# A change to a kernel

A Trainium2 kernel in raw Bass. Each change is traced through the code before it is run; then its result is given, and at the end why.

## The inputs

From the reference program:

~~~python
kernel_name = 'mk_audio_tower_d1_tok_audfeat512_r4_f575de'
~~~

The reference program's inputs, by name, type and shape:

~~~text
x: float32 [64, 256, 128]
L0_tok_W: float32 [128, 640]
L0_tok_b: float32 [128]
L0_tok_gamma: float32 [128]
L0_tok_beta: float32 [128]
L0_attn_pos_emb: float32 [1, 511, 128]
L0_attn_Wq: float32 [128, 128]
L0_attn_bq: float32 [128]
L0_attn_Wk: float32 [128, 128]
L0_attn_bk: float32 [128]
L0_attn_Wv: float32 [128, 128]
L0_attn_bv: float32 [128]
L0_attn_Wp: float32 [128, 128]
L0_attn_bp: float32 [128]
L0_attn_Wo: float32 [128, 128]
L0_attn_bo: float32 [128]
L0_attn_pos_bias_u: float32 [8, 16]
L0_attn_pos_bias_v: float32 [8, 16]
L0_ffn_Wa: float32 [3, 160, 160]
L0_ffn_ba: float32 [3, 160]
L0_ffn_Ws: float32 [3, 160, 160]
L0_ffn_bs: float32 [3, 160]
~~~

## The kernel

This version passes the check below. Parts that the changes do not touch are left out, as marked.

~~~python
import concourse.bass as bass
from concourse import mybir
from concourse.alu_op_type import AluOpType as ALU
from contextlib import ExitStack
F32 = mybir.dt.float32
BF16 = mybir.dt.bfloat16
ACT = mybir.ActivationFunctionType
AX_X = mybir.AxisListType.X
PARTS = 128
QUERY_GROUPS, QUERY_SLOTS = (2, 0, 1, 0), (0, 1, 1, 2, 2, 3)
KEY_GROUPS, KEY_SLOTS = (0, 0, 1, 2), (0, 1, 2, 1, 2, 3)
GROUPS, SLOTS = len(QUERY_GROUPS), len(QUERY_SLOTS)
KEY_PART = tuple(KEY_GROUPS[g] for g in KEY_SLOTS)
EPS = 1e-5
def wait(engine, semaphore, value):
    if not (isinstance(value, int) and value <= 0):
        engine.wait_ge(semaphore, value)
def dram(ap, offset, pattern):
    return bass.AP(tensor=ap.tensor, offset=offset, ap=pattern)
class Shapes:
    def __init__(self, x, conv_w, pos_emb, pos_bias_u):
        self.B, self.S, self.D = x.shape
        self.CONTEXT = conv_w.shape[1] // self.D
        self.T = self.S - self.CONTEXT + 1
        self.P = pos_emb.shape[1]
        self.H, self.DK = pos_bias_u.shape
        self.TT = self.T // 2
        self.QT = self.T // 4
        self.J0 = PARTS
        self.J1 = self.T - PARTS
        self.PAIRS = self.B // 2
        self.ROW = self.B * self.T
        self.SCALE = float(self.DK) ** -0.5
        self.SC = 36
        self.SP = 16 * self.TT // self.SC
        self.VW = self.DK + 1
        self.PW = 512
        self.PROWS = SLOTS * self.DK + 3
        assert self.D == PARTS and self.H * self.DK == self.D and self.T == 252 and self.B == 64
def build(nc, x, tok_w, tok_b, tok_gamma, tok_beta, pos_emb, wq, bq, wk, bk, wv, bv, wp, bp, wo, bo, bias_u, bias_v,
          out):
    s = Shapes(x, tok_w, pos_emb, bias_u)
    scratch = {
        "q": nc.dram_tensor("scratch_q", [GROUPS * PARTS, s.ROW], BF16, kind="Internal").ap(),
        "k": nc.dram_tensor("scratch_k", [GROUPS * PARTS, s.ROW], BF16, kind="Internal").ap(),
        "p": nc.dram_tensor("scratch_p", [s.H * s.PROWS, s.PW], BF16, kind="Internal").ap(),
        "v": nc.dram_tensor("scratch_v", [s.H * PARTS, s.B * 2 * s.VW], F32, kind="Internal").ap(),
        "h": nc.dram_tensor("scratch_h", [2 * s.TT, s.B * s.D], F32, kind="Internal").ap(),
        "i": nc.dram_tensor("scratch_i", [3 * s.H, 2 * s.B * s.TT], BF16, kind="Internal").ap(),
        "o": nc.dram_tensor("scratch_o", [s.H * 2 * s.B // 16 * PARTS, 4 * s.TT], F32, kind="Internal").ap(),
    }
    with ExitStack() as ctx:
        ident = ctx.enter_context(nc.sbuf_tensor("ident", [PARTS, PARTS], F32))
        eps = ctx.enter_context(nc.sbuf_tensor("eps", [PARTS, 1], F32))
        zeros = ctx.enter_context(nc.sbuf_tensor("zeros", [PARTS, 1], F32))
        wo_sb = ctx.enter_context(nc.sbuf_tensor("wo_sb", [PARTS, s.D], F32))
        bias_stack = ctx.enter_context(nc.sbuf_tensor("bias_stack", [3, 2, 4 * s.D], BF16))
        ones_bf = ctx.enter_context(nc.sbuf_tensor("ones_bf", [3, PARTS], BF16))
        spread = ctx.enter_context(nc.sbuf_tensor("spread", [3 * s.H, PARTS], BF16))
        with ExitStack() as early:
            y = early.enter_context(nc.sbuf_tensor("y", [PARTS, s.ROW], F32))
            norm = early.enter_context(nc.sbuf_tensor("norm", [PARTS, 8], F32))
            w_qkv = early.enter_context(nc.sbuf_tensor("w_qkv", [PARTS, 3, s.D], F32))
            biases = early.enter_context(nc.sbuf_tensor("biases", [PARTS, 8], F32))
            conv_block(nc, s, x, tok_w, tok_b, tok_gamma, tok_beta, pos_emb, wq, bq, wk, bk, wv, bv, wp, bp, bias_u,
                       bias_v, wo, bo, w_qkv, biases, wo_sb, bias_stack, ones_bf, spread, ident, eps, zeros, y, norm, scratch)
            project_block(nc, s, w_qkv, biases, bias_stack, ones_bf, ident, eps, zeros, y, norm, scratch)
        attend_block(nc, s, ident, zeros, scratch)
        finish_block(nc, s, wo_sb, bias_stack, ones_bf, spread, eps, scratch, out)
def opener(nc, ctx):
    def sb(name, shape, dt=F32):
        return ctx.enter_context(nc.sbuf_tensor(name, shape, dt))
    def ps(name, shape=(PARTS, 512), dt=F32):
        return ctx.enter_context(nc.psum_tensor(name, list(shape), dt))
    def sem(name):
        return ctx.enter_context(nc.semaphore(name))
    return sb, ps, sem
def conv_block(nc, s, x, tok_w, tok_b, tok_gamma, tok_beta, pos_emb, wq, bq, wk, bk, wv, bv, wp, bp, bias_u, bias_v,
               wo, bo, w_qkv, biases, wo_sb, bias_stack, ones_bf, spread, ident, eps, zeros, y, norm, scratch):
    U = 4
    STEPS = s.PAIRS // U
    NT = 2 * s.T
    with ExitStack() as ctx:
        sb, ps, sem = opener(nc, ctx)
        w_in = sb("w_in", [PARTS, s.CONTEXT * s.D])
        w_t = sb("w_t", [PARTS, s.CONTEXT, PARTS])
        vec = sb("vec", [PARTS, 4])
        x_in = sb("x_in", [PARTS, U, 4 * s.D])
        x_t = sb("x_t", [PARTS, 2, 2 * s.S])
        stats = sb("stats", [PARTS, s.PAIRS, 6])
        mv = sb("mv", [PARTS, 5])
        wp_sb = sb("wp_sb", [PARTS, s.D])
        bias_row = sb("bias_row", [1, 2 * 4 * s.D])
        bias_parts = sb("bias_parts", [1, 3, 2 * 4 * s.D], BF16)
        spread_part = sb("spread_part", [s.H, PARTS], BF16)
        pos_in = sb("pos_in", [PARTS, 4, s.D])
        pos_t = sb("pos_t", [PARTS, s.PW])
        pos_f = sb("pos_f", [PARTS, s.PW])
        pos_r = sb("pos_r", [PARTS, s.PW])
        pos_parts = sb("pos_parts", [PARTS, 3, s.PW], BF16)
        head_mask = sb("head_mask", [PARTS, s.H])
        vu_block = sb("vu_block", [PARTS, s.H])
        c_f = sb("c_f", [s.H, s.PW])
        c_parts = sb("c_parts", [s.H, 3, s.PW], BF16)
        x_tp = [ps(f"x_tp{i}") for i in range(2)]
        y_p = [ps(f"y_p{i}") for i in range(2)]
        w_p = [ps(f"w_p{i}") for i in range(2)]
        pos_tp = ps("pos_tp")
        pos_p = ps("pos_p")
        const_set = sem("const_set")
        weights_loaded = sem("weights_loaded")
# ... lines 112 to 142 left out
        def _(sp):
# ... lines 144 to 146 left out
            def step(k):
                for u in range(U):
                    n = U * k + u
                    wait(sp, x_transposed, n - U + 1)
                    sp.dma_start(x_in[:, u, :].rearrange("p (a c) -> p a c", a=4),
                                 dram(x, 2 * s.S * s.D * n, [[s.D, PARTS], [PARTS * s.D, 4], [1, s.D]]))\
                      .then_inc(x_loaded[u], 16)
            step(0)
            for dst, w in ((w_qkv[:, 0, :], wq), (w_qkv[:, 1, :], wk), (w_qkv[:, 2, :], wv), (wp_sb[:, :], wp),
                           (wo_sb[:, :], wo)):
                sp.dma_start(dst, w).then_inc(weights_loaded, 16)
            for i, v in enumerate((bq, bk, bp)):
                sp.dma_start(biases[:, i:i + 1], v.rearrange("(p a) -> p a", a=1)).then_inc(weights_loaded, 16)
            for i, v in enumerate((bias_u, bias_v)):
                sp.dma_start(biases[:, 3 + i:4 + i], dram(v, 0, [[1, PARTS], [1, 1]])).then_inc(weights_loaded, 16)
            for i, v in enumerate((bv, bo)):
                sp.dma_start(bias_row[0:1, 4 * s.D * i:4 * s.D * (i + 1)].rearrange("p (a c) -> p a c", a=4),
                             dram(v, 0, [[s.D, 1], [0, 4], [1, s.D]])).then_inc(weights_loaded, 16)
# ... lines 165 to 172 left out
            for part in range(3):
                sp.dma_start(bias_stack[part:part + 1, :, :].rearrange("p a c -> p (a c)"), bias_parts[0:1, part, :])\
                  .then_inc(bias_stacked, 16)
                sp.dma_start(spread[s.H * part:s.H * (part + 1), :], spread_part[:, :]).then_inc(spread_placed, 16)
            sp.wait_ge(pos_cut, 2)
            for slot in range(SLOTS):
                sp.dma_start(dram(scratch["p"], s.PW * s.DK * slot,
                                  [[s.PW * s.PROWS, s.H], [s.PW, s.DK], [1, s.PW]]),
                             pos_parts[:, KEY_PART[slot], :]).then_inc(tables_stored, 16)
            for part in range(3):
                sp.dma_start(dram(scratch["p"], s.PW * (SLOTS * s.DK + part), [[s.PW * s.PROWS, s.H], [1, s.PW]]),
                             c_parts[:, part, :]).then_inc(tables_stored, 16)
            sp.wait_ge(bias_stacked, 48)
# ... lines 186 to 188 left out
        def _(pool):
            nc.gpsimd.memset(ident[:, :], 0.0).then_inc(const_set, 1)
            nc.gpsimd.memset(eps[:, :], EPS).then_inc(const_set, 1)
            nc.gpsimd.memset(zeros[:, :], 0.0).then_inc(const_set, 1)
            pool.wait_ge(const_set, 3)
            nc.gpsimd.affine_select(out=ident[:, :], in_=ident[:, :], compare_op=ALU.not_equal, fill=1.0, base=0,
                                    pattern=[[-1, PARTS]], channel_multiplier=1).then_inc(ident_ready, 1)
            pool.wait_ge(ident_ready, 1)
# ... lines 197 to 205 left out
        def _(pe):
            pe.wait_ge(ident_ready, 1)
            pe.wait_ge(w_loaded, 16)
            for tap in range(s.CONTEXT):
                last = nc.tensor.matmul(w_p[tap // 4][:, PARTS * (tap % 4):PARTS * (tap % 4 + 1)],
                                        w_in[:, PARTS * tap:PARTS * (tap + 1)], ident[:, :], start=True, stop=True,
                                        is_transpose=True)
                if tap == 3 or tap == s.CONTEXT - 1:
                    last.then_inc(w_transposed, 1)
            def transpose_x(u, k):
                n = U * k + u
                pe.wait_ge(x_loaded[u], 16 * (k + 1))
                wait(pe, x_copied, n - 1)
                for a in range(4):
                    last = nc.tensor.matmul(x_tp[u % 2][:, PARTS * a:PARTS * (a + 1)],
                                            x_in[:, u, PARTS * a:PARTS * (a + 1)], ident[:, :], start=True,
                                            stop=True, is_transpose=True)
                last.then_inc(x_transposed, 1)
            def convolve(u, n):
                wait(pe, x_copied, n + 1)
                wait(pe, y_copied, n - 1)
                src = x_t[:, u % 2, :].rearrange("p (b c) -> p b c", b=2)
                for tap in range(s.CONTEXT):
                    last = nc.tensor.matmul(y_p[u % 2][:, 0:NT], w_t[:, tap, :], src[:, :, tap:tap + s.T],
                                            start=(tap == 0), stop=(tap == s.CONTEXT - 1))
                last.then_inc(y_ready, 1)
            def step(k):
                for u in range(U):
                    transpose_x(u, k)
                    if not (isinstance(k, int) and k == 0 and u == 0):
                        convolve((u - 1) % U, U * k + u - 1)
# ... lines 237 to 239 left out
            for a in range(4):
                rows = min(PARTS, s.P - PARTS * a)
                last = nc.tensor.matmul(pos_tp[:, PARTS * a:PARTS * a + rows], pos_in[0:rows, a, :],
                                        ident[0:rows, 0:rows], start=True, stop=True, is_transpose=True)
            last.then_inc(pos_transposed, 1)
            step(1)
# ... lines 246 to 258 left out
        def _(act):
# ... lines 260 to 264 left out
            def copy_x(u, n):
                act.wait_ge(x_transposed, n + 1)
                wait(act, y_ready, n - 1)
                nc.scalar.activation(x_t[:, u % 2, :], x_tp[u % 2][:, :], ACT.Copy).then_inc(x_copied, 1)
            def copy_y(u, n):
                act.wait_ge(y_ready, n + 1)
                nc.scalar.activation(y[:, bass.ds(NT * n, NT)], y_p[u % 2][:, 0:NT], ACT.Identity,
                                     bias=vec[:, 0:1]).then_inc(y_copied, 1)
            def step(k):
                for u in range(U):
                    copy_x(u, U * k + u)
                    if not (isinstance(k, int) and k == 0 and u == 0):
                        copy_y((u - 1) % U, U * k + u - 1)
# ... lines 278 to 282 left out
            act.wait_ge(setup, 3)
            nc.scalar.activation(pos_f[:, 0:s.P], pos_p[:, 0:s.P], ACT.Identity, bias=biases[:, 2:3])\
              .then_inc(pos_biased, 1)
            with act.Fori(2, STEPS) as k:
# ... lines 287 to 289 left out
            act.wait_ge(const_set, 3)
            nc.scalar.activation(mv[:, 2:3], mv[:, 1:2], ACT.Sqrt, bias=eps[:, 0:1]).then_inc(std_ready, 1)
        @block.vector
        def _(dve):
            dve.wait_ge(weights_loaded, 192)
            nc.vector.tensor_scalar(biases[:, 5:6], biases[:, 0:1], biases[:, 3:4], s.SCALE, ALU.add, ALU.mult)\
              .then_inc(setup, 1)
            nc.vector.tensor_scalar(biases[:, 6:7], biases[:, 4:5], biases[:, 3:4], s.SCALE, ALU.subtract, ALU.mult)\
              .then_inc(setup, 1)
            nc.vector.memset(pos_f[:, s.P:s.PW], 0.0).then_inc(setup, 1)
            dve.wait_ge(setup, 3)
            dve.wait_ge(mask_set, 3)
            nc.vector.tensor_scalar(vu_block[:, :], head_mask[:, :], biases[:, 6:7], None, ALU.mult)\
              .then_inc(vu_ready, 1)
            nc.vector.memset(c_f[:, s.P:s.PW], 0.0).then_inc(setup, 1)
            dve.wait_ge(c_ready, 1)
            nc.vector.tensor_copy(c_f[:, 0:s.P], pos_tp[0:s.H, 0:s.P]).then_inc(setup, 1)
            dve.wait_ge(setup, 5)
            nc.vector.memset(ones_bf[:, :], 1.0).then_inc(setup, 1)
            dve.wait_ge(ident_ready, 1)
            nc.vector.tensor_copy(spread_part[:, :].rearrange("p (h v) -> p h v", h=s.H),
# ... lines 311 to 333 left out
            dve.wait_ge(vec_loaded, 48)
            nc.vector.tensor_tensor(norm[:, 0:1], mv[:, 4:5], vec[:, 1:2], ALU.mult).then_inc(norm_step, 1)
            dve.wait_ge(norm_step, 2)
            nc.vector.tensor_tensor(mv[:, 3:4], mv[:, 0:1], norm[:, 0:1], ALU.mult).then_inc(norm_step, 1)
            dve.wait_ge(norm_step, 3)
            nc.vector.tensor_tensor(norm[:, 1:2], vec[:, 2:3], mv[:, 3:4], ALU.subtract)
def project_block(nc, s, w_qkv, biases, bias_stack, ones_bf, ident, eps, zeros, y, norm, scratch):
    U = 4
    STEPS = s.PAIRS // U
    NT = 2 * s.T
    GB = 2 * U
    with ExitStack() as ctx:
# ... lines 346 to 384 left out
        KV_STORES = GROUPS + 1
# ... lines 386 to 388 left out
            def store_h(u, k):
                n = U * k + u
                sp.wait_ge(h_copied, n + 1)
                sp.dma_start(dram(scratch["h"], 2 * s.D * n,
                                  [[s.B * s.D, s.TT], [s.TT * s.B * s.D, 2], [1, 2 * s.D]]),
                             h_sb[:, u, :, :].rearrange("p (a b) c -> p a (b c)", a=2)).then_inc(h_stored[u], 16)
# ... lines 395 to 413 left out
            def step(k):
                for u in range(U):
                    store_h(u, k)
                if not (isinstance(k, int) and k < 2):
                    store_group(k)
# ... lines 419 to 434 left out
            def cut_keys(u, k, slot):
                n = U * k + u
                pool.wait_ge(k_biased, n + 1)
                left, zero = k_f[:, u % 2, :], zeros[:, :].to_broadcast([PARTS, NT])
                part = [k_parts[:, j, slot, NT * u:NT * (u + 1)] for j in range(3)]
                nc.gpsimd.tensor_tensor(left, left, part[0], ALU.subtract).then_inc(k_step, 1)
                pool.wait_ge(k_step, 3 * n + 1)
                nc.gpsimd.tensor_tensor(part[1], left, zero, ALU.add).then_inc(k_step, 1)
                pool.wait_ge(k_step, 3 * n + 2)
                nc.gpsimd.tensor_tensor(part[2], left, part[1], ALU.subtract).then_inc(k_step, 1)
# ... lines 445 to 454 left out
            def turn_h(u, n):
                pe.wait_ge(h_ready, n + 1)
                wait(pe, h_copied, n - 1)
                src = h_t[:, u % 2, :].rearrange("p (b a t) -> p a b t", b=2, a=2)
                for a in range(2):
                    for b in range(2):
                        c = PARTS * (2 * a + b)
                        last = nc.tensor.matmul(h_p[u % 2][0:s.TT, c:c + PARTS], src[:, a, b, :], ident[:, :],
                                                start=True, stop=True, is_transpose=True)
                last.then_inc(h_turned, 1)
            def turn_xn(u, n):
                pe.wait_ge(xn_ready, n + 1)
                wait(pe, xn_copied, n - 1)
                for a in range(2):
                    for b in range(2):
                        c = s.T * b + s.TT * a
                        last = nc.tensor.matmul(xn_p[u % 2][:, c:c + s.TT], xn[:, u % 2, 2 * a + b, :],
                                                ident[0:s.TT, 0:s.TT], start=True, stop=True, is_transpose=True)
                last.then_inc(xn_turned, 1)
# ... lines 474 to 491 left out
            def step(k):
                for u in range(U):
                    n = U * k + u
                    turn_h(u, n)
                    if not (isinstance(k, int) and n < 2):
                        turn_xn((u - 2) % U, n - 2)
                    if not (isinstance(k, int) and n < 3):
                        project((u - 3) % U, n - 3)
# ... lines 500 to 508 left out
        def _(act):
            def make_h(u, n):
                wait(act, h_turned, n - 1)
                nc.scalar.activation(h_t[:, u % 2, :], y[:, bass.ds(NT * n, NT)], ACT.Relu, bias=norm[:, 1:2],
                                     scale=norm[:, 0:1]).then_inc(h_ready, 1)
            def copy_h(u, k):
                n = U * k + u
                act.wait_ge(h_turned, n + 1)
                wait(act, h_stored[u], 16 * k)
                wait(act, xn_ready, n - U + 1)
                nc.scalar.activation(h_sb[:, u, :, :].rearrange("p a c -> p (a c)"), h_p[u % 2][0:s.TT, :], ACT.Copy)\
                  .then_inc(h_copied, 1)
            def deviation(u, n):
                act.wait_ge(moments_ready, n + 1)
                nc.scalar.activation(std[:, u, :], mv[:, u, :, 1], ACT.Sqrt, bias=eps[0:s.TT, 0:1])\
                  .then_inc(std_ready, 1)
            def copy_xn(u, n):
                act.wait_ge(xn_turned, n + 1)
                wait(act, v_projected, n - 1)
                nc.scalar.activation(xn_t[:, u % 2, :], xn_p[u % 2][:, 0:NT], ACT.Copy).then_inc(xn_copied, 1)
# ... lines 529 to 549 left out
            def step(k, slot, last=False):
                for u in range(U):
                    n = U * k + u
                    if not (last and u == U - 1):
                        make_h((u + 1) % U, n + 1)
                    copy_h(u, k)
                    if not (isinstance(k, int) and n < 1):
                        deviation((u - 1) % U, n - 1)
                    if not (isinstance(k, int) and n < 2):
                        copy_xn((u - 2) % U, n - 2)
                    if not (isinstance(k, int) and n < 3):
                        copy_qkv((u - 3) % U, k if u >= 3 else k - 1, slot if u >= 3 else 1 - slot)
# ... lines 562 to 576 left out
            def stats_of(u, n):
                dve.wait_ge(h_copied, n + 1)
                for a in range(4):
                    last = nc.vector.bn_stats(stats[:, u, a, :], h_sb[:, u, a, :])
                last.then_inc(stats_done, 1)
            def invert(u, n):
                dve.wait_ge(std_ready, n + 1)
                nc.vector.reciprocal(rstd[:, u, :], std[:, u, :]).then_inc(rstd_ready, 1)
            def moments(u):
                for a in range(4):
                    last = nc.vector.bn_aggr(mv[:, u, a, :], stats[:, u, a, :])
                last.then_inc(moments_ready, 1)
            def normalise(u, n):
                dve.wait_ge(rstd_ready, n + 1)
                wait(dve, xn_turned, n - 1)
                for a in range(4):
                    last = nc.vector.tensor_scalar(xn[:, u % 2, a, :], h_sb[:, u, a, :], mv[:, u, a, 0:1],
                                                   rstd[:, u, a:a + 1], ALU.subtract, ALU.mult)
                last.then_inc(xn_ready, 1)
# ... lines 596 to 610 left out
            def step(k, slot):
                for u in range(U):
                    n = U * k + u
                    stats_of(u, n)
                    dve.wait_ge(stats_done, n + 1)
                    if isinstance(k, int) and n < 1:
                        moments(u)
                    else:
                        invert((u - 1) % U, n - 1)
                        moments(u)
                        normalise((u - 1) % U, n - 1)
                    if not (isinstance(k, int) and n < 4):
                        cut_queries(u, k - 1, 1 - slot)
# ... lines 624 to 633 left out
def attend_block(nc, s, ident, zeros, scratch):
    UNITS = 2 * s.H
    ITERS = 4
    G = UNITS * ITERS
    IB = s.B // ITERS
    NP = IB // 2
    HALF = IB // 2
    QUAD = IB // 4
    CT = 7
    CHUNKS = s.QT // CT
    CN = CT * s.B
    STACK = SLOTS * s.DK
    CROWS = s.PROWS
    CYCLE = 2 * ITERS
    INVERTED = G - ITERS
    SC, SP = s.SC, s.SP
    WINDOWS = 4
    WW = s.QT - 1 + PARTS
    EW = 256
    AHEAD = ITERS + 1
    HEADS = (G - 1 - AHEAD) // CYCLE
    BESIDE = (((ITERS, 6),), ((ITERS, 7), (ITERS, 8)),
              ((AHEAD, 0),), ((AHEAD, 1),), ((AHEAD, 2),), ((AHEAD, 3),), ((AHEAD, 4),), ((AHEAD, 5),))
    BEFORE = 6
    EARLY = ITERS * CHUNKS + BEFORE
    assert CHUNKS == 9 and NP == len(BESIDE)
    with ExitStack() as ctx:
        sb, ps, sem = opener(nc, ctx)
        pos = sb("pos", [CROWS, WINDOWS, WW], BF16)
        q_all = sb("q_all", [CROWS, 2, s.B, s.TT], BF16)
        bd_t = sb("bd_t", [PARTS, 2, s.B, 2, s.TT])
        bd_in = sb("bd_in", [PARTS, 4, QUAD, 2, s.TT])
        ones_row = sb("ones_row", [3, s.T], BF16)
# ... lines 667 to 681 left out
        ones_set = sem("ones_set")
        ones_placed = sem("ones_placed")
# ... lines 684 to 706 left out
        def wait_copied(engine, q):
            if isinstance(q, int) and q < EARLY:
                engine.wait_ge((bd_copied, bd_copied_dve)[q % 2], q // 2 + 1)
            else:
                engine.wait_ge(bd_copied, q + 1 - EARLY // 2)
        def chunk_place(j, c):
            first = (j // 2) % 2 * s.QT + CT * c
            return bd_t[:, j // ITERS, :, j % 2, first:first + CT].rearrange("p b t -> p t b")
        def chunk_made(c):
            return bd_p[c % 3][:, 0:CN].rearrange("p (t b) -> p t b", t=CT)
        def window_rows(i):
            head, quarter, tile = i // CYCLE, (i // 2) % 4, i % 2
            first = PARTS * tile + s.T - s.QT - s.QT * quarter
            return dram(scratch["p"], head * CROWS * s.PW + first, [[s.PW, CROWS], [1, WW]])
        def query_rows(head, tile, b0):
            group = s.DK * s.ROW
            return dram(scratch["q"], head * GROUPS * group + b0 * s.T + tile * HALF * s.TT,
                        [[group, 3], [s.ROW, 2 * s.DK], [1, HALF * s.TT]])
        def key_rows(head, first, columns):
            group = s.DK * s.ROW
            return dram(scratch["k"], head * GROUPS * group + first, [[group, 2], [s.ROW, 3 * s.DK], [1, columns]])
        block = ctx.enter_context(nc.Block())
        @block.sync
        def _(sp):
            def load_position_scores(g, quarter):
                unit, b0 = g // ITERS, (g % ITERS) * IB + quarter * QUAD
                wait(sp, s_ready, NP * (g - 1) + NP // 4 * (quarter + 1))
                if quarter == 0:
                    wait_copied(sp, CHUNKS * ITERS * (unit + 1) - 1)
                sp.dma_start(bd_in[:, quarter, :, :, :].rearrange("p b j t -> p (b j t)"),
                             bd_t[:, bass.ds(unit % 2, 1), bass.ds(b0, QUAD), :, :]
                             .rearrange("p a b j t -> p (a b j t)"))\
                  .then_inc(bd_loaded[quarter], 16)
            def load_queries_keys(g, half):
                unit, head = g // ITERS, g // (2 * ITERS)
                b0 = (g % ITERS) * IB + half * HALF
                wait(sp, s_ready, NP * (g - 1) + NP // 2 * (half + 1))
                sp.dma_start(q_in[:, half, :, :].rearrange("p b t -> p (b t)"),
                             query_rows(head, unit % 2, b0))\
                  .then_inc(qk_loaded[half], 16)
                sp.dma_start(k_in[:, half, :, :].rearrange("p b t -> p (b t)"),
                             key_rows(head, b0 * s.T, HALF * s.T))\
                  .then_inc(qk_loaded[half], 16)
            def load_values(g, half):
                head = g // (2 * ITERS)
                b0 = (g % ITERS) * IB + half * HALF
                wait(sp, o_ready, NP // 2 * (g - 1) + NP // 4 * (half + 1))
                sp.dma_start(v_in[:, half, :, :, :].rearrange("p b j c -> p (b j c)"),
                             dram(scratch["v"], head * PARTS * s.B * 2 * s.VW + b0 * 2 * s.VW,
                                  [[s.B * 2 * s.VW, PARTS], [1, HALF * 2 * s.VW]])).then_inc(v_loaded[half], 16)
            def store_o(g):
                sp.wait_ge(o_copied, g + 1)
                row = IB // 4 * s.TT
                sp.dma_start(dram(scratch["o"], g * PARTS * row, [[row, PARTS], [1, row]]),
                             o_sb[:, :, :].rearrange("p m t -> p (m t)")).then_inc(o_stored, 16)
            def load_first_queries(unit):
                for b0 in range(0, s.B, HALF):
                    sp.dma_start(q_all[0:STACK, unit, b0:b0 + HALF, :].rearrange("p b t -> p (b t)"),
                                 query_rows(0, unit, b0)).then_inc(first_queries_loaded[unit], 16)
            load_first_queries(0)
            for i in range(WINDOWS):
                sp.dma_start(pos[:, i, :], window_rows(i)).then_inc(first_pos_loaded, 16)
            sp.wait_ge(ones_placed, 32)
            load_first_queries(1)
            for half in range(2):
# ... lines 772 to 778 left out
            def step(g, first=False, last=False):
                if not last:
                    load_position_scores(g + 1, 0)
                if not first:
                    load_values(g, 1)
                    store_o(g - 1)
                if not last:
                    load_position_scores(g + 1, 1)
                    load_queries_keys(g + 1, 0)
                    load_position_scores(g + 1, 2)
                    load_values(g + 1, 0)
                    load_position_scores(g + 1, 3)
                    load_queries_keys(g + 1, 1)
# ... lines 792 to 798 left out
        def _(pool):
            def load_positions(i):
                wait(pool, pos_loaded, 16 * (i - WINDOWS))
                wait(pool, bd_ready, CHUNKS * (i - WINDOWS + 1))
                pool.dma_start(pos[:, bass.ds(i % WINDOWS, 1), :].rearrange("p a c -> p (a c)"), window_rows(i))\
                  .then_inc(pos_loaded, 16)
            def load_queries(i):
                wait(pool, q_all_loaded, 32 * (i - ITERS))
                wait(pool, bd_ready, CHUNKS * ITERS * (i // ITERS))
                unit = i // ITERS + 1
                for half in range(2):
                    b0 = (i % ITERS) * IB + half * HALF
                    pool.dma_start(q_all[0:STACK, bass.ds(unit % 2, 1), bass.ds(b0, HALF), :]
                                   .rearrange("p a b t -> p (a b t)"), query_rows(unit // 2, unit % 2, b0))\
                      .then_inc(q_all_loaded, 16)
            for i in range(ITERS):
                load_positions(i + WINDOWS)
            def load_sums(g):
                pool.wait_ge(o_stored, 16 * (g + 1))
                wait(pool, inverse_ready, g)
                row = IB // 4 * s.TT
                pool.dma_start(sums[:, :], dram(scratch["o"], (g * PARTS + s.DK) * row,
                                                [[32 * row, 4], [SC, SP // 4], [1, SC]])).then_inc(sums_loaded, 16)
            def cut_inverse(g):
                pool.wait_ge(inverse_ready, g + 1)
                wait(pool, inverse_stored, 16 * g)
                zero = zeros[0:SP, :].to_broadcast([SP, SC])
                nc.gpsimd.tensor_tensor(inverse_parts[:, 0, :], inverse[:, :], zero, ALU.add).then_inc(inverse_step, 1)
                pool.wait_ge(inverse_step, 4 * g + 1)
# ... lines 828 to 834 left out
                pool.wait_ge(inverse_step, 4 * g + 4)
                pool.dma_start(dram(scratch["i"], g * SP * SC, [[SC, SP], [G * SP * SC, 3], [1, SC]]),
                               inverse_parts[:, :, :]).then_inc(inverse_stored, 16)
            def step(i):
                load_queries(i)
                load_positions(i + WINDOWS)
                if not (isinstance(i, int) and i < BEHIND + 1):
                    cut_inverse(i - BEHIND - 1)
                if not (isinstance(i, int) and i < BEHIND):
                    load_sums(i - BEHIND)
            BEHIND = ITERS + 3
# ... lines 846 to 855 left out
        def _(pe):
            pe.wait_ge(ones_placed, 32)
            pe.wait_ge(o_cleared, 1)
            def position_chunk(i, j, c):
# ... lines 860 to 863 left out
                if not (isinstance(q, int) and q < 0):
                    wait_copied(pe, q)
                unit, part = j // ITERS, (j // 2) % 2
                for t in range(CT):
                    query = CT * c + t
                    window = s.QT - 1 - query
                    last = nc.tensor.matmul(bd_p[c % 3][:, s.B * t:s.B * (t + 1)],
                                            pos[:, j % WINDOWS, window:window + PARTS],
                                            q_all[:, unit, :, part * s.QT + query], start=True, stop=True)
                last.then_inc(bd_ready, 1)
            def scores(g, p):
                half, quarter = p // (NP // 2), p // (NP // 4)
                if p % (NP // 2) == 0:
                    pe.wait_ge(qk_loaded[half], 32 * (g + 1))
                if p % (NP // 4) == 0:
                    pe.wait_ge(bd_loaded[quarter], 16 * (g + 1))
                wait(pe, exp_done, 2 * (NP * g + p - 1))
                for i in range(2):
                    b, b4 = (2 * p + i) % HALF, (2 * p + i) % QUAD
                    bank, c = s_p[p % 2], s.T * i
                    nc.tensor.matmul(bank[0:s.TT, c:c + s.J0], bd_in[:, quarter, b4, 0, :], ident[:, :], start=(i == 0),
                                     stop=False, is_transpose=True, skip_group_check=True)
                    nc.tensor.matmul(bank[0:s.TT, c + s.J0:c + s.T], bd_in[0:s.J1, quarter, b4, 1, :],
                                     ident[0:s.J1, 0:s.J1], start=False, stop=False, is_transpose=True,
                                     skip_group_check=True)
                    last = nc.tensor.matmul(bank[0:s.TT, c:c + s.T], q_in[:, half, b, :], k_in[:, half, b, :],
                                            start=False, stop=True, skip_group_check=True)
                last.then_inc(s_ready, 1)
            def turn_weights(n, p):
                pe.wait_ge(exp_done, 2 * (n + 1))
                wait(pe, e_copied, n - 1)
                for i in range(2):
                    for j in range(2):
                        c = s.T * i + s.TT * j
                        last = nc.tensor.matmul(e_p[p % 2][:, c:c + s.TT], e_sb[:, p % 2, i, PARTS * j:PARTS * (j + 1)],
                                                ident[0:s.TT, 0:s.TT], start=True, stop=True, is_transpose=True)
                last.then_inc(e_turned, 1)
            def values(n, g, p, j):
                half = p // (NP // 2)
                if j == 0:
                    if p % (NP // 2) == 0:
                        pe.wait_ge(v_loaded[half], 16 * (g + 1))
                    if p == 0:
# ... lines 907 to 916 left out
            def step(g, j, more, first=False):
                for p in range(NP):
                    scores(g, p)
                    for ahead, c in BESIDE[p]:
                        if ahead <= more:
                            position_chunk(g + ahead, (j + ahead) % CYCLE, c)
                    if p % 2 == 0 and not (first and p < 4):
                        values(NP * g + p - 4, g if p >= 4 else g - 1, (p - 4) % NP, 1)
                    if not (first and p < 1):
                        turn_weights(NP * g + p - 1, (p - 1) % NP)
                    if p % 2 and not (first and p < 3):
                        values(NP * g + p - 3, g if p >= 3 else g - 1, (p - 3) % NP, 0)
            pe.wait_ge(first_queries_loaded[0], 16 * s.B // HALF)
            pe.wait_ge(first_pos_loaded, 16 * WINDOWS)
            for i in range(ITERS):
                for c in range(CHUNKS):
                    position_chunk(i, i, c)
            pe.wait_ge(const_set, 1)
            pe.wait_ge(first_queries_loaded[1], 16 * s.B // HALF)
            for c in range(BEFORE):
                position_chunk(ITERS, ITERS, c)
            step(0, 0, AHEAD, first=True)
            with pe.Fori(0, HEADS) as head:
                for j in range(CYCLE):
                    step(head * CYCLE + 1 + j, (1 + j) % CYCLE, AHEAD)
            for g in range(HEADS * CYCLE + 1, G - ITERS):
                step(g, g % CYCLE, min(AHEAD, G - 1 - g))
            with pe.Fori(G - ITERS, G) as g:
                step(g, 0, 0)
            turn_weights(NP * G - 1, NP - 1)
            values(NP * G - 4, G - 1, NP - 4, 1)
            values(NP * G - 2, G - 1, NP - 2, 0)
            values(NP * G - 2, G - 1, NP - 2, 1)
        @block.scalar
        def _(act):
            def copy_chunk(i, j, c, g):
                if c == 0:
                    for quarter in range(4):
                        act.wait_ge(bd_loaded[quarter], 16 * (g + 1))
                act.wait_ge(bd_ready, CHUNKS * i + c + 1)
                nc.scalar.activation(chunk_place(j, c), chunk_made(c), ACT.Copy).then_inc(bd_copied, 1)
            def exps(n, p):
                act.wait_ge(max_ready, n + 1)
                wait(act, e_turned, n - 1)
                for i in range(2):
                    nc.scalar.activation(e_sb[:, p % 2, i, 0:s.T], s_p[p % 2][0:s.TT, s.T * i:s.T * (i + 1)], ACT.Exp,
                                         bias=neg_max[:, p % 4, i:i + 1]).then_inc(exp_done, 1)
            def step(g, j, more):
                for p in range(NP):
                    for ahead, c in BESIDE[p]:
                        if ahead <= more:
                            copy_chunk(g + ahead, (j + ahead) % CYCLE, c, g)
                    exps(NP * g + p, p)
            act.wait_ge(ones_set, 1)
            for unit in range(2):
                act.dma_start(q_all[STACK:CROWS, unit, :, :].rearrange("p (c b) t -> p c (b t)", b=2),
                              ones_row[:, :].unsqueeze(1).to_broadcast([3, s.B // 2, s.T])).then_inc(ones_placed, 16)
            for q in range(0, EARLY, 2):
                act.wait_ge(bd_ready, q + 1)
                nc.scalar.activation(chunk_place(q // CHUNKS, q % CHUNKS), chunk_made(q % CHUNKS), ACT.Copy)\
                  .then_inc(bd_copied, 1)
            step(0, 0, AHEAD)
            with act.Fori(0, HEADS) as head:
                for j in range(CYCLE):
                    step(head * CYCLE + 1 + j, (1 + j) % CYCLE, AHEAD)
            for g in range(HEADS * CYCLE + 1, G - ITERS):
                step(g, g % CYCLE, min(AHEAD, G - 1 - g))
            with act.Fori(G - ITERS, G) as g:
                step(g, 0, 0)
        @block.vector
        def _(dve):
            def maxima(n, p):
                dve.wait_ge(s_ready, n + 1)
                nc.vector.tensor_reduce(neg_max[:, p % 4, :],
                                        s_p[p % 2][0:s.TT, 0:2 * s.T].rearrange("p (b t) -> p b t", b=2), AX_X,
                                        ALU.max, negate=True).then_inc(max_ready, 1)
            def copy_weights(n, g, p):
                dve.wait_ge(e_turned, n + 1)
                if not (isinstance(n, int) and n < 4):
                    dve.wait_ge(o_ready, (NP // 2) * g + p // 2 - 1)
                nc.vector.tensor_copy(e_t[:, p % 4, :], e_p[p % 2][:, 0:2 * s.T]).then_inc(e_copied, 1)
            def copy_o(g):
                dve.wait_ge(o_ready, NP // 2 * (g + 1))
                wait(dve, o_stored, 16 * g)
                nc.vector.tensor_copy(o_sb[:, :, :].rearrange("p m t -> p (m t)"), o_p[:, 0:s.TT * IB // 4])\
                  .then_inc(o_copied, 1)
            def invert_sums(g):
                dve.wait_ge(sums_loaded, 16 * (g + 1))
                wait(dve, inverse_step, 4 * g)
                nc.vector.reciprocal(inverse[:, :], sums[:, :]).then_inc(inverse_ready, 1)
            def step(g, first=False, sums=True):
                for p in range(NP):
                    if p == NP - 2 and sums and not (isinstance(g, int) and g < 3):
                        invert_sums(g - 3)
                    maxima(NP * g + p, p)
                    if p == 2 and not first:
                        copy_o(g - 1)
                    if not (first and p < 1):
                        copy_weights(NP * g + p - 1, g if p else g - 1, (p - 1) % NP)
            nc.vector.memset(ones_row[:, :], 1.0).then_inc(ones_set, 1)
            nc.vector.memset(e_sb[:, :, :, s.T:EW], 0.0).then_inc(const_set, 1)
            nc.vector.memset(o_p[:, :], 0.0).then_inc(o_cleared, 1)
# ... lines 1019 to 1027 left out
            for g in range(INVERTED + 3, G):
                step(g, sums=False)
            copy_weights(NP * G - 1, G - 1, NP - 1)
            copy_o(G - 1)
def finish_block(nc, s, wo_sb, bias_stack, ones_bf, spread, eps, scratch, out):
    U = 4
    QUARTERS = 4
    STEPS = 2 * QUARTERS
    N = STEPS * U
    TILES = 4
    NT = TILES * s.TT
    with ExitStack() as ctx:
# ... lines 1040 to 1074 left out
        def inverse_rows(k):
            return dram(scratch["i"], k * U * NT, [[STEPS * U * NT, 3 * s.H], [1, QUARTERS * U * NT]])
        block = ctx.enter_context(nc.Block())
        @block.sync
        def _(sp):
# ... lines 1080 to 1082 left out
            def load(k, u):
                n = U * k + u
                wait(sp, o_normed, n - U + 1)
                sp.dma_start(o_in[:, u, :],
                             dram(scratch["o"], k * iteration + 32 * u * row,
                                  [[STEPS * iteration, s.H], [row, s.DK], [1, row]])).then_inc(o_loaded[u], 16)
                wait(sp, r_ready, n - U + 1)
                sp.dma_start(h_in[:, u, :].rearrange("p (m c) -> p m c", m=TILES),
                             dram(scratch["h"], (k // QUARTERS * s.TT * s.B + k % QUARTERS * 16 + u) * s.D,
                                  [[s.B * s.D, s.TT], [4 * s.D, TILES], [1, s.D]])).then_inc(h_loaded[u], 16)
            load(0, 0)
            load(0, 1)
            for q in range(QUARTERS):
                g = s.H * STEPS - QUARTERS + q
                sp.dma_start(sums[:, q, :], dram(scratch["o"], g * iteration + s.DK * row,
                                                 [[32 * row, 4], [s.SC, s.SP // 4], [1, s.SC]]))\
                  .then_inc(sums_loaded, 16)
# ... lines 1100 to 1105 left out
        def _(pool):
            def add(k, u):
                n = U * k + u
                pool.wait_ge(z_ready, n + 1)
                wait(pool, out_stored[u], 16 * k)
                nc.gpsimd.tensor_tensor(out_sb[:, u, :, :], r_sb[:, u, :, :], z_sb[:, u, :, :], ALU.add)\
                  .then_inc(out_ready, 1)
            pool.wait_ge(sums_step, 5)
            for part in range(3):
                pool.dma_start(dram(scratch["i"], (part * s.H * STEPS + s.H * STEPS - QUARTERS) * U * NT,
                                    [[s.SC, s.SP], [U * NT, QUARTERS], [1, s.SC]]),
                               inverse_parts[:, part, :, :]).then_inc(inverse_stored, 16)
# ... lines 1118 to 1125 left out
        def _(pe):
            pe.wait_ge(inverse_loaded[0], 16)
            def spread_inverse(k, u):
                wait(pe, o_normed, U * k + u - U + 1)
                nc.tensor.matmul(inverse_p[u][:, 0:NT], spread[:, :], inverse[:, k, NT * u:NT * u + NT],
                                 start=True, stop=True).then_inc(inverse_ready, 1)
            def project(k, u):
                n = U * k + u
                pe.wait_ge(o_normed, n + 1)
                wait(pe, r_ready, n - U + 1)
                bank = a_p[u]
                nc.tensor.matmul(bank[0:s.TT, :], ones_bf[:, 0:s.TT], bias_stack[:, 1, :], start=True, stop=False,
                                 skip_group_check=True)
                for m in range(TILES):
                    last = nc.tensor.matmul(bank[0:s.TT, s.D * m:s.D * m + s.D], o_n[:, u, s.TT * m:s.TT * m + s.TT],
                                            wo_sb[:, :], start=False, stop=True, skip_group_check=True)
                last.then_inc(attention_ready, 1)
            def step(k, last=False):
                for u in range(U):
                    if not (last and u >= U - 2):
                        spread_inverse(k if u < 2 else k + 1, (u + 2) % U)
                    project(k, u)
# ... lines 1148 to 1157 left out
        def _(act):
            def deviation(n, u):
                act.wait_ge(moments_ready, n + 1)
                nc.scalar.activation(std[:, u, :], mv[:, u, :, 1], ACT.Sqrt, bias=eps[0:s.TT, 0:1])\
                  .then_inc(std_ready, 1)
            def normed(n, u):
                act.wait_ge(coefficients_ready, n + 1)
                wait(act, out_ready, n - 1)
                for b in range(TILES):
                    last = nc.scalar.activation(z_sb[:, u, b, :], r_sb[:, u, b, :], ACT.Identity,
                                                bias=shift[:, u, b:b + 1], scale=scale[:, u, b:b + 1])
                last.then_inc(z_ready, 1)
            def store(k, u):
                n = U * k + u
                act.wait_ge(out_ready, n + 1)
                act.dma_start(dram(out, ((k % QUARTERS * 16 + u) * s.T + k // QUARTERS * s.TT) * s.D,
                                  [[s.D, s.TT], [4 * s.T * s.D, TILES], [1, s.D]]),
                             out_sb[:, u, :, :]).then_inc(out_stored[u], 16)
            def step(k):
                for u in range(U):
                    n = U * k + u
                    deviation(n, u)
                    if not (isinstance(k, int) and u < 2):
                        normed(n - 2, (u - 2) % U)
                    if not (isinstance(k, int) and u < 3):
                        store(k if u >= 3 else k - 1, (u - 3) % U)
# ... lines 1184 to 1195 left out
            def divide(k, u):
                n = U * k + u
                dve.wait_ge(inverse_ready, n + 1)
                dve.wait_ge(o_loaded[u], 16 * (k + 1))
                wait(dve, attention_ready, n - U + 1)
                nc.vector.tensor_tensor(o_n[:, u, :], o_in[:, u, :], inverse_p[u][:, 0:NT], ALU.mult)\
                  .then_inc(o_normed, 1)
            def residual(k, u):
                n = U * k + u
                dve.wait_ge(attention_ready, n + 1)
                dve.wait_ge(h_loaded[u], 16 * (k + 1))
                wait(dve, out_ready, n - U + 1)
                nc.vector.tensor_tensor(r_sb[:, u, :, :].rearrange("p b c -> p (b c)"), a_p[u][0:s.TT, :],
                                        h_in[:, u, :], ALU.add).then_inc(r_ready, 1)
                dve.wait_ge(r_ready, n + 1)
                for b in range(TILES):
                    last = nc.vector.bn_stats(stats[:, u, b, :], r_sb[:, u, b, :])
                last.then_inc(stats_done, 1)
            def moments(u):
                for b in range(TILES):
                    last = nc.vector.bn_aggr(mv[:, u, b, :], stats[:, u, b, :])
                last.then_inc(moments_ready, 1)
            def invert(n, u):
                dve.wait_ge(std_ready, n + 1)
                nc.vector.reciprocal(scale[:, u, :], std[:, u, :]).then_inc(scale_ready, 1)
            def shift_of(n, u):
                dve.wait_ge(scale_ready, n + 1)
                nc.vector.scalar_tensor_tensor(shift[:, u, :], mv[:, u, :, 0], -1.0, scale[:, u, :], ALU.mult,
                                               ALU.mult).then_inc(coefficients_ready, 1)
            def step(k, last=False):
                for u in range(U):
                    n = U * k + u
                    if not (last and u == U - 1):
                        divide(k if u < U - 1 else k + 1, (u + 1) % U)
                    residual(k, u)
                    dve.wait_ge(stats_done, n + 1)
                    if isinstance(k, int) and n < 1:
                        moments(u)
                    else:
                        invert(n - 1, (u - 1) % U)
                        moments(u)
                        shift_of(n - 1, (u - 1) % U)
# ... lines 1238 to 1256 left out
_INS = ["x", "L0_tok_W", "L0_tok_b", "L0_tok_gamma", "L0_tok_beta", "L0_attn_pos_emb", "L0_attn_Wq", "L0_attn_bq",
        "L0_attn_Wk", "L0_attn_bk", "L0_attn_Wv", "L0_attn_bv", "L0_attn_Wp", "L0_attn_bp", "L0_attn_Wo",
        "L0_attn_bo", "L0_attn_pos_bias_u", "L0_attn_pos_bias_v"]
def kernel(**inputs):
# ... lines 1261 to 1266 left out
    for name in _INS:
        a = _np.ascontiguousarray(inputs[name])
        arrays[f"in_{name}"] = a
        args.append(nc.dram_tensor(f"in_{name}", a.shape, _mybir.dt.from_np(a.dtype), kind="ExternalInput").ap())
    batches, steps, channels = inputs["x"].shape
    frames = steps - inputs["L0_tok_W"].shape[1] // channels + 1
    out = nc.dram_tensor("out_0", (batches, frames, channels), _mybir.dt.float32, kind="ExternalOutput").ap()
# ... lines 1274 to 1277 left out
~~~

## The check

Each version is built for the chip and then run in the instruction-level simulator with its race detector on. The run must end, and the outputs must be finite and agree with the reference within bounds. A version can fail by a data race, a semaphore race, a deadlock, NaN or inf, wrong values, a read of memory that it has not written, or a refusal by the build. The simulator fills memory that was never written with NaN and refuses most reads of bytes that still belong to an earlier tile.

## Change 1, to the kernel above

~~~diff
--- before.py
+++ after.py
@@ -63,7 +63,8 @@
             w_qkv = early.enter_context(nc.sbuf_tensor("w_qkv", [PARTS, 3, s.D], F32))
             biases = early.enter_context(nc.sbuf_tensor("biases", [PARTS, 8], F32))
             conv_block(nc, s, x, tok_w, tok_b, tok_gamma, tok_beta, pos_emb, wq, bq, wk, bk, wv, bv, wp, bp, bias_u,
-                       bias_v, wo, bo, w_qkv, biases, wo_sb, bias_stack, ones_bf, spread, ident, eps, zeros, y, norm, scratch)
+                       bias_v, wo, bo, w_qkv, biases, wo_sb, bias_stack, ones_bf, spread, ident, eps, zeros, y, norm,
+                       scratch)
             project_block(nc, s, w_qkv, biases, bias_stack, ones_bf, ident, eps, zeros, y, norm, scratch)
         attend_block(nc, s, ident, zeros, scratch)
         finish_block(nc, s, wo_sb, bias_stack, ones_bf, spread, eps, scratch, out)
@@ -963,14 +964,10 @@
                                          bias=neg_max[:, p % 4, i:i + 1]).then_inc(exp_done, 1)
             def step(g, j, more):
                 for p in range(NP):
+                    exps(NP * g + p, p)
                     for ahead, c in BESIDE[p]:
                         if ahead <= more:
                             copy_chunk(g + ahead, (j + ahead) % CYCLE, c, g)
-                    exps(NP * g + p, p)
-            act.wait_ge(ones_set, 1)
-            for unit in range(2):
-                act.dma_start(q_all[STACK:CROWS, unit, :, :].rearrange("p (c b) t -> p c (b t)", b=2),
-                              ones_row[:, :].unsqueeze(1).to_broadcast([3, s.B // 2, s.T])).then_inc(ones_placed, 16)
             for q in range(0, EARLY, 2):
                 act.wait_ge(bd_ready, q + 1)
                 nc.scalar.activation(chunk_place(q // CHUNKS, q % CHUNKS), chunk_made(q % CHUNKS), ACT.Copy)\
~~~

### Trace

1. Hunk by hunk.
- Hunk 1 wraps the argument list of the `conv_block` call; the arguments are the same in number and order.
- Hunk 2, in `step` of the scalar queue of `attend_block`, moves `exps(NP * g + p, p)` ahead of the `BESIDE[p]` copies. It touches `e_sb`, `s_p`, `bd_t`, `bd_p`, `exp_done` and `bd_copied`.
- Hunk 2 also deletes `act.wait_ge(ones_set, 1)` and the two `act.dma_start` calls into `q_all[STACK:CROWS, unit, :, :]`, each with `.then_inc(ones_placed, 16)`.

2. Hunk 1: the call still ends `..., zeros, y, norm, scratch)`, and the signature ends `ident, eps, zeros, y, norm, scratch`. Only whitespace differs, so this closes.

3. The moved `exps`: can the new order form a cycle between ScalarE and TensorE? Here NP = 16/2 = 8, and each pair has two exps.
- TensorE at pair p issues `scores(g, p)`, then the chunks of `BESIDE[p]`, then value and turning work. `scores` for pair n waits `exp_done` >= 2*(n-1), which is met by exps up to pair n-2.
- ScalarE at pair n now waits `max_ready` >= n+1 first. That comes from `maxima(n)`, which needs `s_ready` >= n+1, and `scores` sits before the chunks of the same pair.
- `exps` also waits `e_turned` >= n-1, given by turning pair n-2, which TensorE issues at pair n-1 after that pair's chunks.
- Those chunks wait for earlier chunk copies. The lines that define `q` in `position_chunk` are left out. The banks rotate as `bd_p[c % 3]` with CHUNKS = 9, so three banks suggest a distance of three chunks, though the printed lines do not fix it.

4. Trips under a distance of three, at g = 0. EARLY = 4*9+6 = 42 chunks are copied beforehand.
- At p = 0 the chunk is (4, 6), number 42, which needs chunk 39, copied before the loop.
- At p = 1 the chunks are 43 and 44, needing 40 and 41, both from before the loop.
- At p = 2 the chunk is (5, 0), number 45, needing 42, copied by ScalarE at p = 0.
- A middle pair, p = 5, has chunk (5, 3), number 48, needing 45, copied at p = 2.
- The last pair, p = 7, has chunk (5, 5), number 50, needing 47, copied at p = 4.

Each needed copy is at least two pairs back, so moving `exps` within a pair closes no loop at that distance. In the last four iterations `more` is 0, so there are no copies and the order is unchanged.

5. Does the move lose an ordering on data? `exps` still carries both of its waits, and `copy_chunk` keeps its `bd_loaded[quarter]` waits at c == 0 and its `bd_ready` wait. `bd_copied` is still incremented in chunk order on one queue. No wait was dropped there.

6. The deleted block: who waits on `ones_placed`?
- TensorE begins with `pe.wait_ge(ones_placed, 32)`, before any `position_chunk`.
- The sync queue runs `load_first_queries(0)` and four `window_rows` loads, then `sp.wait_ge(ones_placed, 32)`, before `load_first_queries(1)`.

Both waits survive. The removed increments were 16 for unit 0 and 16 for unit 1, in total 32, exactly the value awaited. No other printed line increments `ones_placed`; the VectorE memset of `ones_row` increments `ones_set`. After the change the semaphore stays at its starting value on the printed lines.

7. Could an omitted line still supply 32? The passing code's two DMAs account for the entire threshold, and each surviving wait is written for their completion. An additional unseen source would have let the waits pass before the ones rows landed. The printed code gives no support for one.

8. Following the stall.
- TensorE never issues chunk 0, so `bd_ready` stays 0.
- ScalarE now enters `for q in range(0, EARLY, 2)` directly and stops at `act.wait_ge(bd_ready, 1)`.
- VectorE reaches `maxima`, which needs `s_ready` >= 1, and stops.
- The sync queue stops before the unit 1 queries.
- The gpsimd queue eventually lacks `bd_ready`.

No engine can proceed into `finish_block`.

9. Would the unwritten rows be read first? `q_all` rows STACK to CROWS-1, rows 96 to 98 for DK = 16 (6*16 = 96), were written by the deleted DMAs. The matmul reads `q_all[:, unit, :, ...]` over all CROWS rows and would meet bytes that nothing has written through `q_all`. That matmul stands behind the `ones_placed` wait, so the fault stays hidden behind the stall. DK = 16 is inferred only from `CHUNKS == 9` fitting unrelated sizes and is not needed; the rows are unwritten for any DK.

10. Correction to step 9: `CHUNKS` comes from T, not from DK. The finding about rows STACK to CROWS-1 holds.

11. Weighing. The moved `exps` appears harmless. The missing increments stop TensorE and the sync queue on every schedule, before the unwritten rows could be read. The forecast is a hang at `pe.wait_ge(ones_placed, 32)`.

Verdict before the run: it deadlocks (chance of passing: 2 in 100).

### Result

The version deadlocked.

~~~text
DeadlockException: Deadlock detected!
simulate(): machine quiescent with 29 timeline(s) still parked — deadlock:
  core 0 I-2600: parked on SemWait { wait: SyncWait { sync_type: semaphore, id: 160, ant_name: Some("ones_placed"), wait_mode: sem_ge_imm, wait_value: Some(32), wait_reg: None }, receive_overhead_ns: 0 }
  core 0 I-2825: parked on SemWait { wait: SyncWait { sync_type: semaphore, id: 166, ant_name: Some("bd_ready"), wait_mode: sem_ge_imm, wait_value: Some(9), wait_reg: None }, receive_overhead_ns: 8 }
  core 0 I-3117: parked on SemWait { wait: SyncWait { sync_type: semaphore, id: 160, ant_name: Some("ones_placed"), wait_mode: sem_ge_imm, wait_value: Some(32), wait_reg: None }, receive_overhead_ns: 12 }
  core 0 I-6815: parked on SemWait { wait: SyncWait { sync_type: semaphore, id: 166, ant_name: Some("bd_ready"), wait_mode: sem_ge_imm, wait_value: Some(1), wait_reg: None }, receive_overhead_ns: 8 }
[cut]
~~~

## Trying a fix

Steps 6 to 8 found this fault. The message has I-2600 and I-3117 parked on `ones_placed` at wait value 32, the two surviving waits, and others on `bd_ready` at 9 and 1; it is cut after that. A repair can restore both 16-count DMAs behind `ones_set`, which also write rows STACK to CROWS-1.

~~~diff
--- before.py
+++ after.py
@@ -969,4 +969,8 @@
                         if ahead <= more:
                             copy_chunk(g + ahead, (j + ahead) % CYCLE, c, g)
+            act.wait_ge(ones_set, 1)
+            for unit in range(2):
+                act.dma_start(q_all[STACK:CROWS, unit, :, :].rearrange("p (c b) t -> p c (b t)", b=2),
+                              ones_row[:, :].unsqueeze(1).to_broadcast([3, s.B // 2, s.T])).then_inc(ones_placed, 16)
             for q in range(0, EARLY, 2):
                 act.wait_ge(bd_ready, q + 1)
~~~

The two DMAs bring `ones_placed` to 32 and write the ones rows before any `position_chunk`, so both parked waits open. The moved `exps` stays, and is the remaining risk: the first fault hid it. Its waits are intact, and each chunk needs a copy from an earlier pair if the left-out definition of `q` uses a distance of three. A transitive ordering through `bd_copied`, such as the reload of `bd_in` or `q_all`, could still matter, but those also wait `s_ready` or `bd_ready`. Chance of passing: 86 in 100.

The patched version passed the check.

The run confirms that the restored block ends the stall and that the moved `exps` passes along with it; the patched version was not run on a chip. The patch cures the fault: it supplies both increments and the bytes behind them, with no added order beyond the original. It gives up only the deletion. The forecast's distance of three is a guess at left-out lines, marked as such. The patched version differs from the passing kernel only in the moved `exps` and in the rewrapped `conv_block` call, so its run tested the move by itself.

## Why change 1 failed

The rule comes from the code: a wait for at least 32 needs increments that total 32, and a queue that stops at such a wait issues nothing behind it. Before the change, the two DMAs behind `act.wait_ge(ones_set, 1)` supplied both the count and the ones rows. A chip would hang too, because the Trainium skill's page "Debugging Trainium Hangs" names unsatisfiable semaphore waits as a cause of kernel hangs; not run.

The trace in hindsight. The forecast before the run was right, and step 6 decided it. Step 9's "inferred only from `CHUNKS == 9`" is false: `CHUNKS` is `s.QT // CT` = 63 // 7 = 9 and holds no `DK`, as step 10 corrects. Steps 3 and 4 rested on a guessed distance of three, since the lines of `position_chunk` that set `q` are left out; the pass with `exps` still moved shows no deadlock from the move in the simulator, but does not confirm the distance. In step 8, "VectorE reaches `maxima`" rested on left-out vector lines. `bd_copied_dve` and the scalar loop's stride of 2 suggest that VectorE copies the odd early chunks first and likely parks there. The second fault, unwritten rows `STACK:CROWS`, is absent from the patched version, since the same DMAs write them.

To carry over. When a change removes a block that ends in `.then_inc`, look for every surviving wait on that semaphore on all queues, and total the increments that remain. Then check who else writes the bytes that the block wrote.
